# Two conditioned residual attention layers over eight sequences

A Trainium2 kernel in raw Bass, and a series of changes to it. Each change is traced through the code, then its result is given.

`cond_two_layers` runs layer 0 and then layer 1 over eight batches of 512 tokens; layer 1 works through 32 pairs of batch and head group with `att1`, `tail1` and `max1`. Python generators queue the instructions per engine with `put`, and `interleave` always resumes the generator whose position is lowest. Each `put` with a `sig` returns a tick, a semaphore and its count, and later instructions wait on ticks. `Ring` objects hand out SBUF tiles and PSUM banks together with the ticks of their last users. The matrix products of `product` split each operand into a high and a low part and accumulate in PSUM; in layer 1, exps go into the three `Pb` tiles, are summed into the tile of step 0 (`pk`), and `DEN` reduces that sum for the normalisation.

## The inputs

The reference program's inputs, by name, type and shape:

~~~text
x: float32 [8, 512, 512]
cond_2048: float32 [8, 1024]
mask_BxSx1_fk1: float32 [8, 512, 1]
mask_BxS_ff1: float32 [8, 512]
L0_cond_ln_w: float32 [512]
L0_cond_ln_b: float32 [512]
L0_cond_Wq: float32 [512, 512]
L0_cond_bq: float32 [512]
L0_cond_Wk: float32 [512, 512]
L0_cond_bk: float32 [512]
L0_cond_Wv: float32 [512, 512]
L0_cond_bv: float32 [512]
L0_cond_W_emb: float32 [1024, 1024]
L0_cond_b_emb: float32 [1024]
L0_cond_ln2_w: float32 [512]
L0_cond_ln2_b: float32 [512]
L0_cond_W_out: float32 [512, 512]
L0_cond_b_out: float32 [512]
L1_cond_norm_w: float32 [512]
L1_cond_norm_b: float32 [512]
L1_cond_q_w: float32 [512, 512]
L1_cond_q_b: float32 [512]
L1_cond_k_w: float32 [512, 512]
L1_cond_k_b: float32 [512]
L1_cond_v_w: float32 [512, 512]
L1_cond_v_b: float32 [512]
L1_cond_emb_w: float32 [1024, 1024]
L1_cond_emb_b: float32 [1024]
L1_cond_sb_norm_w: float32 [512]
L1_cond_sb_norm_b: float32 [512]
L1_cond_out_w: float32 [512, 512]
L1_cond_out_b: float32 [512]
~~~

## The kernel

This version passes the check below. Parts that the changes do not touch are left out, as marked.

~~~python
from contextlib import ExitStack
import concourse.bass as bass
from concourse import mybir
ALU = mybir.AluOpType
ACT = mybir.ActivationFunctionType
AX = mybir.AxisListType
F32 = mybir.dt.float32
FR = mybir.dt.float32r
B, T, D, TE = 8, 512, 512, 1024
NT = T // 128
NC = D // 128
EPS = 1e-5
NEG = 1000000.0
H0, H1 = 8, 16
NG = 4
RM, RX, RE = 96, 98, 100
class Counter:
    def __init__(self, handle):
        self.h, self.n = handle, 0
    def add(self, k):
        self.n += k
        return (self, self.n)
class Queues:
    def __init__(self, nc, ctx):
        self.nc, self.ctx, self.sems = nc, ctx, {}
        self.q = {e: [] for e in ("pe", "act", "dve", "pool", "sp")}
        self.seen = {e: {} for e in self.q}
    def sem(self, name):
        if name not in self.sems:
            self.sems[name] = Counter(self.ctx.enter_context(self.nc.semaphore("s_" + name)))
        return self.sems[name]
    def put(self, eng, fn, waits=(), sig=None):
        need = []
        for w in flat(waits):
            if self.seen[eng].get(w[0], 0) < w[1]:
                self.seen[eng][w[0]] = w[1]
                need.append(w)
        s = self.sem(sig) if sig else None
        step = 16 if eng == "sp" else 1
        self.q[eng].append((fn, need, s, step))
        return s.add(step) if s else None
    def run(self, eng, e):
        for fn, need, s, step in self.q[eng]:
            for c, v in need:
                e.wait_ge(c.h, v)
            ins = fn(e)
            if s:
                ins.then_inc(s.h, step)
def flat(ws):
    for w in ws:
        if w is None:
            continue
        if isinstance(w, tuple):
            yield w
        else:
            yield from flat(w)
def raw32(ap):
    return ap.bitcast(F32) if ap.dtype == FR else ap
class Ring:
    def __init__(self, bufs):
        self.bufs = bufs
        self.free = [(i, []) for i in range(len(bufs))]
    def take(self):
        assert self.free, "taken again before its readers were queued"
        i, w = self.free.pop(0)
        return i, self.bufs[i], w
    def release(self, i, *ticks):
        self.free.append((i, list(ticks)))
def interleave(*gens):
    live = [[g, (b - a) / total, a] for g, total, a, b in gens if g is not None]
    while live:
        it = min(live, key=lambda x: x[2])
        try:
            it[2] += next(it[0]) * it[1]
        except StopIteration:
            live.remove(it)
def chain(*gens):
    for g in gens:
        if g is not None:
            yield from g
def cond_two_layers(nc, A, out):
    ctx = ExitStack()
    with ctx:
        Q = Queues(nc, ctx)
        put = Q.put
        def sb(name, shape, dt=F32, c=ctx):
            return c.enter_context(nc.sbuf_tensor(name, shape, dt))
        md = nc.dram_tensor("mask_scratch", [2, B, T], F32, kind="Internal").ap()
        qkd = nc.dram_tensor("stack_scratch", [2, 2, 2, 128, T], F32, kind="Internal").ap()
        x1d = nc.dram_tensor("x1_scratch", [B, T, D], F32, kind="Internal").ap()
# ... lines 91 to 122 left out
        ET = sb("ET", [128, NC, T], c=c0)
# ... lines 124 to 146 left out
        vf = sb("vf", [128, NT, D], c=c1)
        Pb = Ring([sb(f"Pb{i}", [128, 4, T], c=c1) for i in range(3)])
        rd = sb("rd", [128, NT, NG, 4], c=c1)
        sel = sb("sel", [128, 36], c=c1)
        nx = sb("nx", [128, 2, 16], c=c1)
        nxh = sb("nxh", [16, 128], FR, c=c1)
        nxl = sb("nxl", [16, 128], FR, c=c1)
        ps = [ctx.enter_context(nc.psum_tensor(f"ps{i}", [128, 512], F32)) for i in range(8)]
        work = Ring([ps[0], ps[1]])
        aux = Ring([ps[2], ps[3], ps[4]])
        aux2 = Ring([ps[5], ps[6], ps[7]])
        sbank = Ring([ps[2], ps[3]])
        tbank = Ring([ps[4], ps[5]])
        PV, DEN = ps[6], ps[7]
        t_c = put("pool", lambda e: e.memset(ones[:], 1.0), sig="ones")
        t_c0 = put("pool", lambda e: e.memset(ident[:], 0.0), sig="const")
        t_id = put("pool", lambda e: e.affine_select(out=ident[:], in_=ident[:], compare_op=ALU.not_equal,
                                                     fill=1.0, base=0, pattern=[[-1, 128]],
                                                     channel_multiplier=1), [t_c0], sig="const")
        t_mh = put("pool", lambda e: e.memset(mhalf[:], -0.5), sig="const")
        def load(name, dst, src, waits=()):
            dst, src = raw32(dst), raw32(src)
            return put("sp", lambda e: e.dma_start(dst, src), waits, sig=name)
        t_mk = load("l_mk", mk[:], A["mk"])
        t_cT = load("l_cT", cT[:], A["cT"])
        t = put("act", lambda e: e.activation(cS[:], cT[:], ACT.Tanh, scale=0.5), [t_cT], "c_tanh")
        t2 = put("dve", lambda e: e.tensor_scalar(cU[:], cT[:], 0.5, None, ALU.mult), [t_cT], "c_half")
        t_cS = put("dve", lambda e: e.scalar_tensor_tensor(out=cS[:], in0=cS[:], scalar=1.0, in1=cU[:],
                                                           op0=ALU.add, op1=ALU.mult), [t, t2], "c_silu")
        state = {"mod": [], "lnb": [], "cols": [], "bv": [], "bo": [], "bq": [], "bk": [], "w": {},
                 "lnb_use": []}
        wfree = {n: [] for n in "qkvo"}
        yfree = {"yb": [], "sT": [], "t": [], "s": []}
        stored = {}
        def prep_cols(L):
            t = load(f"l_cols{L}", cols[:, 0:16], A[f"cols{L}"], [state["cols"]])
            i, lb, lw = vt.take()
            for c in range(NC):
                tl = put("dve", lambda e, c=c: e.tensor_scalar(lb[:, c * 128:(c + 1) * 128], ident[:], 0.0,
                                                               cols[:, 4 + c:5 + c], ALU.mult, ALU.add),
                         [t, t_id, lw], "lnb_b")
            state["cols_in"], state["lnb_in"] = t, tl
            state["lnb"] = [i, lb]
            state["cols"], state["lnb_use"] = [tl], []
        def prep_cols_end():
            vt.release(state["lnb"][0], *state["lnb_use"])
        def prep_w(L, n, bk=None):
            bk = bk or work
            fold = n != "o"
            i, bank, bw = bk.take() if fold else (None, None, [])
            for kt_ in range(NC):
                j, raw, rw = wr.take()
                tr = load(f"l_w{j}", raw[:], A[f"W{n}{L}"][kt_ * 128:(kt_ + 1) * 128, :], rw)
                sc = cols[:, kt_:kt_ + 1] if fold else 1.0
                hi, lo = Wh[n][:, kt_, :], Wl[n][:, kt_, :]
                th = put("act", lambda e, a=hi, r=raw, s=sc: e.activation(a, r[:], ACT.Identity, scale=s),
                         [tr, state["cols_in"], wfree[n]], f"w_hi")
                tl = put("dve", lambda e, a=lo, h=hi, r=raw, s=sc: e.scalar_tensor_tensor(
                    out=a, in0=r[:], scalar=s, in1=h.bitcast(F32), op0=ALU.mult, op1=ALU.subtract),
                    [tr, th, state["cols_in"], wfree[n]], "w_lo")
                if fold:
                    tm = put("pe", lambda e, k=kt_, r=raw, b_=bank, lb=state["lnb"][1]: e.matmul(
                        b_[:], lb[:, k * 128:(k + 1) * 128], r[:], start=(k == 0), stop=(k == NC - 1)),
                        [tr, state["lnb_in"], bw], "w_bias")
                    wr.release(j, th, tl, tm)
                else:
                    wr.release(j, th, tl)
                yield 1.0
            wfree[n] = []
            state["w"][n] = [th, tl]
            state["cols"] += [th, tl]
            if not fold:
                tb_ = load(f"l_bo", boB[:], A[f"bo{L}"].partition_broadcast(128), [state["bo"]])
                state["bo_in"], state["bo"] = tb_, []
                return
            state["lnb_use"] += [tm]
            dst = bvB if n == "v" else bqB
            if n == "v" or (n == "q" and L == 0):
                tb_ = load(f"l_b{n}", dst[:], A[f"b{n}{L}"].partition_broadcast(128), [state["b" + n]])
                ta = put("dve", lambda e, d=dst, b_=bank: e.tensor_tensor(d[:], b_[:], d[:], ALU.add),
                         [tb_, tm], "b_row")
                bk.release(i, ta)
                state["b" + n + "_in"], state["b" + n] = ta, []
            else:
                col = bqc if n == "q" else bkc
                j, raw, rw = wr.take()
                tb_ = load(f"l_w{j}", raw[:], A[f"b{n}{L}"].partition_broadcast(128), rw)
                ta = put("dve", lambda e, r=raw, b_=bank: e.tensor_tensor(r[:], b_[:], r[:], ALU.add),
                         [tb_, tm], "b_row")
                bk.release(i, ta)
                for c in range(NC):
                    td = put("dve", lambda e, r=raw, c=c: e.tensor_tensor(
                        r[:, c * 128:(c + 1) * 128], r[:, c * 128:(c + 1) * 128], ident[:], ALU.mult),
                        [ta, t_id], "b_diag")
                tc = put("dve", lambda e, r=raw, k=col: e.tensor_reduce(
                    k[:], r[:].rearrange("p (c n) -> p c n", c=NC), AX.X, ALU.add),
                    [td, state["b" + n]], "b_col")
                wr.release(j, tc)
                state["b" + n + "_in"], state["b" + n] = tc, []
            yield 1.0
        def prep_mod(L, bk=None):
            bk = bk or work
            for half in range(2):
                i, bank, bw = bk.take()
                for k in range(8):
                    j, raw, rw = wr.take()
                    tr = load(f"l_w{j}", raw[:], A[f"We{L}"][k * 128:(k + 1) * 128, half * 512:(half + 1) * 512], rw)
                    tm = put("pe", lambda e, k=k, r=raw, b_=bank: e.matmul(
                        b_[0:B, :], cS[:, k, :], r[:], start=(k == 0), stop=(k == 7)), [tr, t_cS, bw], "e_mm")
                    wr.release(j, tm)
                    yield 0.9
                j, raw, rw = wr.take()
                tb_ = load(f"l_w{j}", raw[0:B, :], A[f"be{L}"][half * 512:(half + 1) * 512].partition_broadcast(B), rw)
                ta = put("dve", lambda e, r=raw, b_=bank: e.tensor_tensor(r[0:B, :], b_[0:B, :], r[0:B, :], ALU.add),
                         [tb_, tm], "e_row")
                bk.release(i, ta)
                i, bank, bw = bk.take()
                for c in range(NC):
                    tt = put("pe", lambda e, c=c, r=raw, b_=bank: e.transpose(
                        b_[:, c * B:(c + 1) * B], r[0:B, c * 128:(c + 1) * 128], ident[0:B, 0:B]),
                        [ta, t_id, bw], "e_tr")
                wr.release(j, tt)
                src = bank[:, 0:NC * B].rearrange("p (c b) -> p c b", c=NC)
                if half == 0:
                    t1 = put("dve", lambda e, s=src: e.tensor_scalar(mod[:, 0], s, 1.0, 0.5, ALU.add, ALU.mult),
                             [tt, state["mod"]], "e_mod")
                    bk.release(i, t1)
                else:
                    for c in range(NC):
                        t2 = put("dve", lambda e, c=c, s=src: e.tensor_scalar(
                            mod[:, 1, c, :], s[:, c, :], 0.5, None, ALU.mult), [tt, state["mod"]], "e_mod")
                    bk.release(i, t2)
                    for c in range(NC):
                        t3 = put("dve", lambda e, c=c: e.scalar_tensor_tensor(
                            out=mod[:, 1, c, :], in0=mod[:, 0, c, :], scalar=cols[:, 12 + c:13 + c],
                            in1=mod[:, 1, c, :], op0=ALU.mult, op1=ALU.add), [t1, t2, state["cols_in"]], "e_mod")
                    for c in range(NC):
                        t3 = put("dve", lambda e, c=c: e.tensor_scalar(
                            mod[:, 0, c, :], mod[:, 0, c, :], cols[:, 8 + c:9 + c], None, ALU.mult),
                            [t3, state["cols_in"]], "e_mod")
                    state["mod_in"], state["mod"] = t3, []
                    state["cols"] += [t3]
                yield 0.9
# ... lines 290 to 311 left out
        def turn(bank, srcs, waits, name):
            for t, s in enumerate(srcs):
                r = put("pe", lambda e, t=t, s=s: e.transpose(bank[:, t * 128:(t + 1) * 128], s, ident[:]),
                        [waits, t_id], name)
            return r
        def product(bank, lh, ll, rh, rl, waits, name, kw=None):
            for k in range(NC):
                def f(e, k=k):
                    e.matmul(bank[:], lh(k), rh(k), start=(k == 0), stop=False)
                    e.matmul(bank[:], lh(k), rl(k), start=False, stop=False)
                    return e.matmul(bank[:], ll(k), rh(k), start=False, stop=(k == NC - 1))
                r = put("pe", f, [waits, kw[k]] if kw else waits, name)
                yield r
        xs = {"free": [], "T": None}
        def xbuf(L, b):
            return xin if L == 0 or b % 2 == 0 else vf
        def load_x(L, b, waits):
            src = A["x"] if L == 0 else x1d
            xs["in", L, b] = load(f"l_x{b % 2}", xbuf(L, b)[:],
                                  src[b].rearrange("(t p) d -> p t d", p=128), waits)
        def norm_x(L, b):
            buf = xbuf(L, b)
            xs["n", L, b] = norm(buf, buf, [xs["in", L, b]] * NT, [], "xn")
        def turn_x(L, b):
            buf = xbuf(L, b)
            xt = []
            for c in range(NC):
                i, bank, bw = work.take()
                tt = turn(bank, [buf[:, t, c * 128:(c + 1) * 128] for t in range(NT)], [xs["n", L, b], bw], "xn_tr")
                th = put("act", lambda e, c=c, b_=bank: e.copy(xTh[:, c, :], b_[:]), [tt, xs["free"]], "xT_hi")
                tl = put("dve", lambda e, c=c, b_=bank: e.tensor_tensor(
                    xTl[:, c, :], b_[:], xTh[:, c, :].bitcast(F32), ALU.subtract), [tt, th, xs["free"]], "xT_lo")
                work.release(i, th, tl)
                xt.append([th, tl])
                yield 0.8
            xs["turned", L, b] = [tt]
            xs["T"] = xt
            if L == 0 and b + 1 < B:
                load_x(0, b + 1, [tt])
        def channel_major(n, g):
            return (lambda k: Wh[n][:, k, g * 128:(g + 1) * 128], lambda k: Wl[n][:, k, g * 128:(g + 1) * 128],
                    lambda k: xTh[:, k, :], lambda k: xTl[:, k, :])
        def token_major(n, t):
            return (lambda k: xTh[:, k, t * 128:(t + 1) * 128], lambda k: xTl[:, k, t * 128:(t + 1) * 128],
                    lambda k: Wh[n][:, k, :], lambda k: Wl[n][:, k, :])
        ys = {}
        def norm_y(L, b, ty):
            ys["n"] = norm(yb, yb, ty, [], "yn")
        def silu_y(L, b):
            bk = aux2 if L == 0 else work
            ys["T"] = []
            xsrc = A["x"] if L == 0 else x1d
            for t in range(NT):
                j, xt, xw = wr.take()
                ys["x", t] = (j, xt, load(f"l_w{j}", xt[:], xsrc[b, t * 128:(t + 1) * 128, :], xw))
            for c in range(NC):
                i, bank, bw = bk.take()
                tt = turn(bank, [yb[:, t, c * 128:(c + 1) * 128] for t in range(NT)], [ys["n"], bw], "yn_tr")
                ta = put("act", lambda e, c=c, b_=bank: e.activation(
                    tb[:], b_[:], ACT.Tanh, scale=mod[:, 0, c, b:b + 1], bias=mod[:, 1, c, b:b + 1]),
                    [tt, state["mod_in"], yfree["t"]], "y_tanh")
                tu = put("dve", lambda e, c=c, b_=bank: e.tensor_scalar(
                    ub[:], b_[:], mod[:, 0, c, b:b + 1], mod[:, 1, c, b:b + 1], ALU.mult, ALU.add),
                    [tt, ta, state["mod_in"], yfree["s"]], "y_u")
                bk.release(i, ta, tu)
                tsf = put("dve", lambda e: e.scalar_tensor_tensor(out=ub[:], in0=tb[:], scalar=1.0, in1=ub[:],
                                                                 op0=ALU.add, op1=ALU.mult), [ta, tu], "y_s")
                yfree["t"] = [tsf]
                tsh = put("pool", lambda e, c=c: e.tensor_scalar(sTh[:, c, :], ub[:], 1.0, 0.0, ALU.mult, ALU.add),
                          [tsf, yfree["sT"]], "s_hi")
                tsl = put("pool", lambda e, c=c: e.tensor_tensor(sTl[:, c, :], ub[:], sTh[:, c, :].bitcast(F32),
                                                                 ALU.subtract), [tsf, tsh, yfree["sT"]], "s_lo")
                yfree["s"] = [tsl]
                ys["T"].append([tsh, tsl])
                yield 0.8
            yfree["yb"] = [tt]
            state["mod"] = [ta, tu]
        def out_y(L, b, tiles):
            bk = aux2 if L == 0 else work
            for t in tiles:
                j, xt, tx = ys["x", t]
                tx = put("pool", lambda e, x=xt: e.tensor_tensor(x[:], x[:], boB[:], ALU.add),
                         [tx, state["bo_in"]], "xb")
                i, bank, bw = bk.take()
                for tm in product(bank, lambda k, t=t: sTh[:, k, t * 128:(t + 1) * 128],
                                  lambda k, t=t: sTl[:, k, t * 128:(t + 1) * 128],
                                  lambda k: Wh["o"][:, k, :], lambda k: Wl["o"][:, k, :],
                                  [state["w"]["o"], bw], "o_mm", ys["T"]):
                    yield 0.65
                to = put("dve", lambda e, x=xt, b_=bank: e.tensor_tensor(x[:], b_[:], x[:], ALU.add), [tm, tx], "o_add")
                bk.release(i, to)
                dst = x1d if L == 0 else out
                tst = load(f"st{j}", dst[b, t * 128:(t + 1) * 128, :], xt[:], [to])
                wr.release(j, tst)
                stored.setdefault((L, b), []).append(tst)
            state["bo"] = [tx]
            yfree["sT"] = [tm]
            wfree["o"] = [tm]
# ... lines 410 to 413 left out
        t_as = put("dve", lambda e: e.memset(Ah[64:128, :, 129:130].bitcast(F32), 1.0), [za], sig="a_set")
        r0 = {}
        def k0(b):
            p = b % 2
            im, mrow_, mw = mB.take()
            tm_ = load("l_mB", mrow_[:], A["m0"][b].partition_broadcast(128), mw)
            tmb = put("dve", lambda e, m=mrow_: e.tensor_scalar(m[:], m[:], 1.0, NEG, ALU.subtract, ALU.mult), [tm_], "mB")
            for g in range(NC):
                i, bank, bw = work.take()
                for tm in product(bank, *channel_major("k", g), [state["w"]["k"], bw], "k_mm", xs["T"]):
                    yield 0.65
# ... lines 425 to 493 left out
        def state0(b):
# ... lines 495 to 497 left out
                def f(e, g=g, b_=bank):
                    n = slice(g * 128, (g + 1) * 128)
                    for t in range(NT):
                        e.matmul(b_[:, n], Eh[:, t, n], vh[:, t, n], start=(t == 0), stop=False)
                        e.matmul(b_[:, n], Eh[:, t, n], vl[:, t, n], start=False, stop=False)
                        r = e.matmul(b_[:, n], El[:, t, n], vh[:, t, n], start=False, stop=(t == NT - 1))
                    return r
# ... lines 505 to 524 left out
            f0["Aw"] = [tl2]
        def y0(b):
            held = None
            for g in range(NC + 1):
                nxt = None
                if g < NC:
                    i, bank, bw = aux.take()
                    tt = turn(bank, [eq[:, t, g * 128:(g + 1) * 128] for t in range(NT)], [r0["eq", b], bw], "q_tr")
                    jh, ah, wh_ = qh.take()
                    jl, al, wl_ = ql.take()
                    th = put("act", lambda e, a=ah, b_=bank: e.copy(a[:], b_[:]), [tt, wh_], "qT_hi")
                    tl = put("dve", lambda e, a=al, h=ah, b_=bank: e.tensor_tensor(
                        a[:], b_[:], h[:].bitcast(F32), ALU.subtract), [tt, th, wl_], "qT_lo")
                    aux.release(i, th, tl)
                    nxt = (g, jh, ah, jl, al, th, tl)
                    yield 0.8
                if held is not None:
                    hg, jh, ah, jl, al, th, tl = held
                    for half in range(2):
                        i, bank, bw = aux2.take()
                        def f(e, half=half, g=hg, b_=bank, ah=ah, al=al):
                            for u in range(2):
                                t = 2 * half + u
                                n, o = slice(t * 128, (t + 1) * 128), b_[:, u * 130:(u + 1) * 130]
                                e.matmul(o, ah[:, n], Ah[:, g, :], start=True, stop=False)
                                e.matmul(o, ah[:, n], Al[:, g, :], start=False, stop=False)
                                r = e.matmul(o, al[:, n], Ah[:, g, :], start=False, stop=True)
                            return r
                        tm = put("pe", f, [th, tl, r0["A", b], bw], "y_mm")
                        y3 = bank[:, 0:260].rearrange("p (u n) -> p u n", u=2)
                        tr = put("dve", lambda e, y3=y3: e.reciprocal(
                            yrc[:].rearrange("p (u h) -> p u h", u=2), y3[:, :, 128:130]),
                            [tm, f0.get("yrc", [])], "y_rc")
                        o4 = yb[:, 2 * half:2 * half + 2, hg * 128:(hg + 1) * 128]
                        ty = put("dve", lambda e, o4=o4, y3=y3: e.tensor_tensor(
                            o4.rearrange("p u (h d) -> p u h d", h=2),
                            y3[:, :, 0:128].rearrange("p u (h d) -> p u h d", h=2),
                            yrc[:].rearrange("p (u h) -> p u h", u=2).unsqueeze(3).to_broadcast([128, 2, 2, 64]),
                            ALU.mult), [tr, yfree["yb"]], "y_sc")
                        aux2.release(i, ty)
                        f0["yrc"] = [ty]
                        yield 0.45
                    qh.release(jh, tm)
                    ql.release(jl, tm)
                held = nxt
            f0["eq"] = [tt]
            f0["A"] = [tm]
            r0["y", b] = [ty] * NT
        s1 = {"stack": {0: [], 1: []}, "qsg": [], "ksg": [], "v": [], "Ps": [], "yT": [], "dT": [], "nx": {0: [], 1: []},
              "mr": [], "rd": [], "nxd": [], "pv": [], "den": []}
        r1 = {}
        mf = {}
        def begin1(after):
            im, mt_, mw = vt.take()
            mrow, mrh, mrl = mt_[0:B, :], sg["q"][0:B, 0, :], sg["q"][0:B, 1, :]
            tm_ = load("l_mr", mrow, A["m1"], mw)
            t1 = put("dve", lambda e: e.tensor_scalar(mrow, mrow, 1.0, NEG, ALU.subtract, ALU.mult), [tm_], "mr")
            t2 = put("act", lambda e: e.copy(mrh, mrow), [t1, after], "mr_hi")
            t3 = put("dve", lambda e: e.tensor_tensor(mrl, mrow, mrh.bitcast(F32), ALU.subtract),
                     [t1, t2, after], "mr_lo")
            mf["m"] = [load("l_mrs0", md[0], mrh, [t2]), load("l_mrs1", md[1], mrl, [t3])]
            s1["qsg"] = mf["m"]
            vt.release(im, t2, t3)
            for i in range(2):
                ta = put("dve", lambda e, i=i: e.memset(Qs[i][RM:RM + 32].bitcast(F32), 1.0), after, "st_set")
                tb_ = put("dve", lambda e, i=i: e.memset(Ks[i][RM:RM + 32].bitcast(F32), 1.0), after, "st_set")
                s1["stack"][i] = [ta, tb_]
            mf["after"] = after
        def v1(b, tiles=range(NT)):
            for t in tiles:
                i, bank, bw = work.take()
                for tm in product(bank, *token_major("v", t), [state["w"]["v"], bw], "v_mm", xs["T"]):
                    yield 0.65
                j, vb, vw = vt.take()
                ta = put("dve", lambda e, v=vb, b_=bank: e.tensor_tensor(v[:], b_[:], bvB[:], ALU.add),
                         [tm, state["bv_in"], vw], "v_add")
                work.release(i, ta)
                tv = put("pool", lambda e, v=vb, t=t: e.tensor_scalar(
                    xbuf(1, b)[:, t, :], v[:], mk[:, b, t:t + 1], 1.0, ALU.mult, ALU.mult),
                    [ta, t_mk1, xs["turned", 1, b], mf["after"]], "v_out")
                vt.release(j, tv)
            wfree["v"] = [tm]
            r1["v", b] = [tv]
        def qk1(b, g):
            par = (4 * b + g) % 2
            for n in "qk":
                col = bqc if n == "q" else bkc
                i, bank, bw = work.take()
                for tm in product(bank, *channel_major(n, g), [state["w"][n], bw], n + "_mm", xs["T"]):
                    yield 0.65
                hi, lo = sg[n][:, 0, :], sg[n][:, 1, :]
                th = put("act", lambda e, a=hi, b_=bank, c=col: e.activation(
                    a, b_[:], ACT.Identity, bias=c[:, g:g + 1]),
                    [tm, s1[n + "sg"], mf["after"], state["b" + n + "_in"]], n + "_hi")
                tl = put("dve", lambda e, a=lo, h=hi, b_=bank, c=col: e.scalar_tensor_tensor(
                    out=a, in0=b_[:], scalar=c[:, g:g + 1], in1=h.bitcast(F32),
                    op0=ALU.add, op1=ALU.subtract), [tm, th, s1[n + "sg"], mf["after"]], n + "_lo")
                work.release(i, th, tl)
                ts = load(f"stq_{n}{par}", qkd[par, "qk".index(n)].rearrange("s p n -> p s n"), sg[n][:],
                          [th, tl, r1.get(("ld", n, par))])
                s1[n + "sg"] = [ts]
                r1[n, b, g] = ts
            if g == NG - 1:
                xs["free"] = [tm]
        def stack1(b, g):
            par = (4 * b + g) % 2
            free = [s1["stack"][par], mf["after"]]
            r1["stack", b, g] = []
            for n, S, rows in (("q", Qs[par], (0, 0, 1)), ("k", Ks[par], (0, 1, 0))):
                for r, p in enumerate(rows):
                    td = load(f"stk{n}{par}", S[32 * r:32 * r + 32, :, :],
                              qkd[par, "qk".index(n), p].rearrange("(j r) n -> r j n", r=32),
                              [r1[n, b, g], free])
                r1["ld", n, par] = [td]
                r1["stack", b, g].append(td)
            if g < 2:
                td = load(f"stm{par}", Ks[par][RM:RM + 2, :, :],
                          md[:, b, :].unsqueeze(1).to_broadcast([2, 4, T]), [mf["m"], free])
                r1["stack", b, g].append(td)
        def max1(b, g):
            par = (4 * b + g) % 2
            for j in range(4):
                for t in range(NT):
                    i, bank, bw = sbank.take()
                    tm = put("pe", lambda e, j=j, t=t, b_=bank: e.matmul(
                        b_[:], Qs[par][0:RX, j, t * 128:(t + 1) * 128], Ks[par][0:RX, j, :], start=True, stop=True),
                        [r1["stack", b, g], bw], "S")
                    tx = put("dve", lambda e, j=j, t=t, b_=bank: e.tensor_reduce(
                        nx[:, par, j * NT + t:j * NT + t + 1], b_[:], AX.X, ALU.max, negate=True),
                        [tm, s1["nx"][par], mf["after"]], "S_max")
                    sbank.release(i, tx)
                    yield 0.216
            i, bank, bw = sbank.take()
            tt = put("pe", lambda e, b_=bank: e.transpose(b_[0:16, 0:128], nx[:, par, :], ident[:]), [tx, bw], "nx_tr")
            th = put("act", lambda e, b_=bank: e.copy(nxh[:], b_[0:16, 0:128]), [tt, s1["nxd"]], "nx_hi")
            tl = put("dve", lambda e, b_=bank: e.tensor_tensor(
                nxl[:], b_[0:16, 0:128], nxh[:].bitcast(F32), ALU.subtract),
                [tt, th, s1["nxd"]], "nx_lo")
            sbank.release(i, th, tl)
            s1["nx"][par] = [tt]
            for r, src in ((RX, nxh), (RX + 1, nxl)):
                td = load(f"nxd{par}", Qs[par][r:r + 1, :, :].rearrange("p j (t n) -> p (j t) n", t=NT),
                          src[:], [th, tl, tm])
            s1["nxd"] = [td]
            r1["nx", b, g] = [td]
        def att1(b, g, after_st):
            par = (4 * b + g) % 2
            prev = None
            def pv(m, pb, te):
                def f(e, m=m, pb=pb):
                    for j in range(4):
                        h = 4 * g + j
                        r = e.matmul(PV[32 * j:32 * j + 32, :], xbuf(1, b)[:, m, h * 32:(h + 1) * 32], pb[:, j, :],
                                     start=(m == 0), stop=(m == NT - 1))
                    return r
                return put("pe", f, [te, r1["v", b], s1["pv"]], "PV")
            tps = None
            for m in range(NT + 1):
                if m < NT:
                    ip, pb, pw = Pb.take()
                    te = []
                    for j in range(4):
                        i, bank, bw = tbank.take()
                        tm = put("pe", lambda e, j=j, m=m, b_=bank: e.matmul(
                            b_[:], Ks[par][0:RE, j, m * 128:(m + 1) * 128], Qs[par][0:RE, j, :], start=True, stop=True),
                            [r1["nx", b, g], bw], "ST")
                        te.append(put("act", lambda e, j=j, b_=bank, pb=pb: e.activation(
                            pb[:, j, :], b_[:], ACT.Exp), [tm, pw, mf["after"]], "P"))
                        tbank.release(i, te[-1])
                        yield 0.216
                    if m == NT - 1:
                        s1["stack"][par] = [tm]
                        if after_st is not None:
                            after_st()
                if prev is not None:
                    pm, pip, ppb, pte = prev
                    tpv = pv(pm, ppb, pte)
                    yield 1.1
                    if pm == 0:
                        ik, pk, tk = pip, ppb, tpv
                    else:
                        eng = "dve" if pm == 1 else "pool"
                        for j in range(4):
                            tps = put(eng, lambda e, j=j, a=pk, c=ppb: e.tensor_tensor(
                                a[:, j, :], a[:, j, :], c[:, j, :], ALU.add), [pte, tk, tps], f"Ps_{eng}")
                        Pb.release(pip, tpv, tps)
                if m < NT:
                    prev = (m, ip, pb, te)
            iy, yT, yw = vt.take()
            tcy = put("act", lambda e: e.copy(yT[:], PV[:]), [tpv, yw], "yT")
            if g == NG - 1 and b + 2 < B:
                load_x(1, b + 2, [tpv, stored[0, b + 2]])
            r1["tail", b, g] = (iy, yT, tcy, tps, ik, pk)
        def tail1(b, g):
            iy, yT, tcy, tps, ik, pk = r1["tail", b, g]
            ta = turn(PV, [yT[:, t * 128:(t + 1) * 128] for t in range(NT)], [tcy], "y1_tr")
            vt.release(iy, ta)
            ty = put("act", lambda e: e.copy(yb[:, :, g * 128:(g + 1) * 128],
                                             PV[:].rearrange("p (t n) -> p t n", t=NT)), [ta, yfree["yb"]], "y1")
            s1["pv"] = [ty]
            yield 1.2
            def f(e):
                for j in range(4):
                    r = e.matmul(DEN[32 * j:32 * j + 32, :], sel[:, 4 - g:36 - g], pk[:, j, :],
                                 start=(g == 0), stop=(g == NG - 1))
                return r
            td = put("pe", f, [tps, s1["den"], t_sel], "den")
            Pb.release(ik, td)
            yield 1.1
            if g == NG - 1:
                idt, dT, dw = vt.take()
                tcd = put("act", lambda e: e.copy(dT[:], DEN[:]), [td, dw], "dT")
                yield 1.0
                tb_ = turn(DEN, [dT[:, t * 128:(t + 1) * 128] for t in range(NT)], [tcd], "d1_tr")
                vt.release(idt, tb_)
                tr = put("dve", lambda e: e.reciprocal(
                    rd[:].rearrange("p t g j -> p t j g"),
                    DEN[:].rearrange("p (t j l) -> p t j l", t=NT, j=4)[:, :, :, 0:4]),
                    [tb_, s1["rd"], mf["after"]], "rd")
                s1["den"] = [tr]
                ys_ = []
                for t in range(NT):
                    ys_.append(put("dve", lambda e, t=t: e.tensor_tensor(
                        yb[:, t, :].rearrange("p (h l) -> p h l", h=H1),
                        yb[:, t, :].rearrange("p (h l) -> p h l", h=H1),
                        rd[:, t, :, :].rearrange("p g j -> p (g j)").unsqueeze(2).to_broadcast([128, H1, 32]),
                        ALU.mult), [ty, tr], "y1_sc"))
                s1["rd"] = [ys_[-1]]
                norm_y(1, b, ys_)
                yield 0.8
        def run(*gs):
            for _ in chain(*gs):
                pass
        load_x(0, 0, [])
        norm_x(0, 0)
        prep_cols(0)
        run(prep_w(0, "k"), turn_x(0, 0))
        for b in range(B):
            past, first = b >= 1, b == 0
            interleave((k0(b), 10.4, 0, 1), (y0(b - 1) if past else None, 6.8, 0.05, 1),
                       (chain(prep_w(0, "v", aux2), prep_w(0, "q", aux2)) if first else None, 10.0, 0.2, 1))
            if past:
                norm_y(0, b - 1, r0["y", b - 1])
            else:
                prep_cols_end()
            interleave((v0(b), 10.4, 0, 1), (turn_e0(b), 3.2, 0.3, 1),
                       (prep_w(0, "o", aux2) if first else None, 4.0, 0, 1))
            if b + 1 < B:
                norm_x(0, b + 1)
            interleave((q0(b), 10.4, 0, 1), (state0(b), 2.6, 0.2, 1),
                       (silu_y(0, b - 1) if past else None, 3.2, 0, 0.9),
                       (prep_mod(0, aux2) if first else None, 16.2, 0, 1))
            interleave((out_y(0, b - 1, range(NT)) if past else None, 10.4, 0, 1),
                       (turn_x(0, b + 1) if b + 1 < B else None, 3.2, 0, 0.9))
        t_mk1 = load("l_mk1", mk[:], A["mk1"], [r0["v", B - 1]])
        load_x(1, 0, [stored[0, 0], xs["turned", 0, B - 1]])
        norm_x(1, 0)
        prep_cols(1)
        interleave((chain(prep_w(1, "q"), prep_w(1, "k"), prep_w(1, "v")), 15.0, 0, 1), (y0(B - 1), 6.8, 0, 0.8))
        prep_cols_end()
        norm_y(0, B - 1, r0["y", B - 1])
        after = list(flat([f0["A"], f0["E"], f0["v"], f0["eq"], f0["ET"], f0["yrc"], f0["ks"][0], f0["ks"][1],
                           r0["krc", B - 1], f0["Aw"], state["bq"], state["bk"]]))
        t_sel = put("pool", lambda e: e.memset(sel[:], 0.0), after, "sel")
        t_sel = put("pool", lambda e: e.memset(sel[:, 4:5], 1.0), [t_sel], "sel")
        begin1(after)
        load_x(1, 1, [stored[0, 1], after])
        interleave((chain(turn_x(1, 0), qk1(0, 0)), 8.4, 0, 1), (silu_y(0, B - 1), 3.2, 0.4, 1))
        stack1(0, 0)
        interleave((chain(v1(0), qk1(0, 1)), 15.6, 0, 1), (out_y(0, B - 1, range(NT)), 10.4, 0.2, 1))
        stack1(0, 1)
        last_psum = [w for r in (aux, aux2) for _, w in r.free]
        for r in (sbank, tbank):
            r.free = [(i, last_psum) for i in range(2)]
        s1["pv"], s1["den"] = list(last_psum), list(last_psum)
        run(max1(0, 0))
        seq = [(b, g) for b in range(B) for g in range(NG)]
        for n, (b, g) in enumerate(seq):
            nx1 = seq[n + 1] if n + 1 < len(seq) else None
            nx2 = seq[n + 2] if n + 2 < len(seq) else None
            fill, cost = [], 0.1
            if nx2:
                fill.append(qk1(*nx2))
                cost += 5.2
            if b == 0 and g < 2:
                fill += [prep_w(1, "o")] if g == 0 else [prep_mod(1)]
                cost += 4.0 if g == 0 else 16.2
            if g == 0 and b >= 1:
                fill += [silu_y(1, b - 1), out_y(1, b - 1, range(0, 1))]
                cost += 5.8
            if g == 1 and b + 1 < B:
                fill += [turn_x(1, b + 1)]
                cost += 3.2
            if g in (1, 2) and b >= 1:
                fill += [out_y(1, b - 1, range(1, 2) if g == 1 else range(2, NT))]
                cost += 2.6 * g
            if g in (2, 3) and b + 1 < B:
                fill += [v1(b + 1, range(0, 1) if g == 2 else range(1, NT))]
                cost += 2.6 if g == 2 else 7.8
            if g == 0 and b + 1 < B:
                norm_x(1, b + 1)
            interleave((att1(b, g, (lambda: stack1(*nx2)) if nx2 else None), 7.8, 0.03, 1),
                       (tail1(*seq[n - 1]) if n else None, 2.3 if seq[n - 1][1] < NG - 1 else 4.1, 0, 0.3),
                       (max1(*nx1) if nx1 else None, 3.5, 0.1, 0.7),
                       (chain(*fill) if fill else None, cost, 0, 1 if len(fill) > 1 else 0.7))
        run(tail1(B - 1, NG - 1), silu_y(1, B - 1), out_y(1, B - 1, range(NT)))
        for j in range(4):
            c = Q.sem(f"st{j}")
            Q.q["sp"].append((lambda e: None, [(c, c.n)], None, 16))
        block = ctx.enter_context(nc.Block())
        @block.sync
        def _(e):
            Q.run("sp", e)
        @block.gpsimd
        def _(e):
            Q.run("pool", e)
        @block.scalar
        def _(e):
            Q.run("act", e)
        @block.vector
        def _(e):
            Q.run("dve", e)
        @block.tensor
        def _(e):
            Q.run("pe", e)
def kernel(**inputs):
# ... lines 851 to 855 left out
    def col(v):
        return v.reshape(NC, 128).T
    def mcol(m):
        return np.ascontiguousarray(m.reshape(B, NT, 128).transpose(2, 0, 1))
# ... lines 860 to 878 left out
    for n, v in a.items():
        v = np.ascontiguousarray(v)
        arrays["in_" + n] = v
        aps[n] = nc.dram_tensor("in_" + n, v.shape, mb.dt.from_np(v.dtype), kind="ExternalInput").ap()
    out = nc.dram_tensor("out_0", (B, T, D), mb.dt.float32, kind="ExternalOutput").ap()
# ... lines 884 to 887 left out
~~~

## The check

Each version is built for the chip and then run in the instruction-level simulator with its race detector on. The run must end, and the outputs must be finite and agree with the reference within bounds. A version can fail by a data race (a PSUM bank conflict among them), a semaphore race, a deadlock, NaN or inf, wrong values, a read of memory that it has not written, or a refusal by the build. The simulator fills memory that was never written with NaN and refuses most reads of bytes that still belong to an earlier tile.

## Change 1, to the kernel above

~~~diff
--- before.py
+++ after.py
@@ -714,15 +714,17 @@
             tcy = put("act", lambda e: e.copy(yT[:], PV[:]), [tpv, yw], "yT")
             if g == NG - 1 and b + 2 < B:
                 load_x(1, b + 2, [tpv, stored[0, b + 2]])
-            r1["tail", b, g] = (iy, yT, tcy, tps, ik, pk)
+            r1["tail", b, g] = (iy, yT, tcy, tk, ik, pk)
         def tail1(b, g):
             iy, yT, tcy, tps, ik, pk = r1["tail", b, g]
+            yield 0.2
             ta = turn(PV, [yT[:, t * 128:(t + 1) * 128] for t in range(NT)], [tcy], "y1_tr")
             vt.release(iy, ta)
+            yield 0.1
             ty = put("act", lambda e: e.copy(yb[:, :, g * 128:(g + 1) * 128],
                                              PV[:].rearrange("p (t n) -> p t n", t=NT)), [ta, yfree["yb"]], "y1")
             s1["pv"] = [ty]
-            yield 1.2
+            yield 0.9
             def f(e):
                 for j in range(4):
                     r = e.matmul(DEN[32 * j:32 * j + 32, :], sel[:, 4 - g:36 - g], pk[:, j, :],
~~~

The change puts `tk` instead of `tps` into the tuple that `att1` leaves for `tail1`, and splits the first wait of `tail1` into three yields. Two things are to be checked: whether the `DEN` matmul waits for every add that writes `pk`, and whether `tail1` queues its reads of `PV` and sets `s1["pv"]` before the next `att1` queues its first `PV` matmul.

In `att1`, `tk` is bound once, by `ik, pk, tk = pip, ppb, tpv`: the tick of the step-0 `PV` matmul, an instruction of the tensor engine itself. After it `pk` is rewritten by twelve adds, four on `dve` for step 1 and eight on `pool` for steps 2 and 3. The `DEN` matmul reads `pk[:, j, :]` behind `[tps, s1["den"], t_sel]`, and `tps` now carries `tk`, so that list names no add.

The other path runs through the next group's exps. Its step 0 refills the old step-2 tile behind `Ps_pool` 4; step 1 refills the old step-3 tile behind 8. `DEN` is queued at 1.2 · 0.3 / 2.3 = 0.157. The last score before it, at 0.137, takes its bank behind a step-0 exp, and its other wait, `r1["nx", b, g]`, was already met by the step-0 scores. The step-3 pool add on `pk[:, 0, :]`, the fifth, is therefore unordered against the first `DEN` matmul, which reads those bytes.

`s1["pv"]` is set at 0.3 · 0.3 / 2.3 = 0.039, and the next `att1` queues `PV` at 0.03 + 8 · 0.216 · 0.97 / 7.8 = 0.245. That order holds; the race on `pk` remains.

Verdict: it fails with a data race.

Result: the version failed with a data race.

~~~text
RaceCondition: Single-core race (core 0)
READ(Pb0) without proper synchronization with prior op WRITE(Pb0) which is Pool instruction #238, but this READ is only synchronized with Pool instructions through #237.
Prior Instruction I-1760 :  PL TensorTensor wait:S[s_Ps_pool]>=4 out=[dt.float32@Pb0_set:[[2048, 128], [1, 512]]] in=[dt.float32@Pb0_set:[[2048, 128], [1, 512]], dt.float32@Pb1_set:[[2048, 128], [1, 512]]] op=AluOpType.add  update:S[s_Ps_pool]++1
Current Instruction I-13999 :  PE Matmult wait:S[s_sel]>=2 out=[dt.float32@ps7_set:[[512, 32], [1, 512]]] in=[dt.float32@Pb0_set:[[2048, 128], [1, 512]], dt.float32@sel_set+4:[[36, 128], [1, 32]]] start_tensor_calc=True stop_tensor_calc=False tile_size=(128, 32) tile_position=(0, 0) 
~~~

## Change 2, to the kernel above

~~~diff
--- before.py
+++ after.py
@@ -778,18 +778,18 @@
                        (turn_x(0, b + 1) if b + 1 < B else None, 3.2, 0, 0.9))
         t_mk1 = load("l_mk1", mk[:], A["mk1"], [r0["v", B - 1]])
         load_x(1, 0, [stored[0, 0], xs["turned", 0, B - 1]])
-        norm_x(1, 0)
         prep_cols(1)
-        interleave((chain(prep_w(1, "q"), prep_w(1, "k"), prep_w(1, "v")), 15.0, 0, 1), (y0(B - 1), 6.8, 0, 0.8))
+        interleave((chain(prep_w(1, "q"), prep_w(1, "k"), prep_w(1, "v")), 15.0, 0, 1), (y0(B - 1), 6.8, 0, 0.6),
+                   (norm_x(1, 0), 3.0, 0.1, 0.5))
         prep_cols_end()
-        norm_y(0, B - 1, r0["y", B - 1])
         after = list(flat([f0["A"], f0["E"], f0["v"], f0["eq"], f0["ET"], f0["yrc"], f0["ks"][0], f0["ks"][1],
                            r0["krc", B - 1], f0["Aw"], state["bq"], state["bk"]]))
         t_sel = put("pool", lambda e: e.memset(sel[:], 0.0), after, "sel")
         t_sel = put("pool", lambda e: e.memset(sel[:, 4:5], 1.0), [t_sel], "sel")
         begin1(after)
         load_x(1, 1, [stored[0, 1], after])
-        interleave((chain(turn_x(1, 0), qk1(0, 0)), 8.4, 0, 1), (silu_y(0, B - 1), 3.2, 0.4, 1))
+        interleave((chain(turn_x(1, 0), qk1(0, 0)), 9.0, 0, 1),
+                   (chain(norm_y(0, B - 1, r0["y", B - 1]), silu_y(0, B - 1)), 6.2, 0, 1))
         stack1(0, 0)
         interleave((chain(v1(0), qk1(0, 1)), 15.6, 0, 1), (out_y(0, B - 1, range(NT)), 10.4, 0.2, 1))
         stack1(0, 1)
@@ -805,7 +805,7 @@
             fill, cost = [], 0.1
             if nx2:
                 fill.append(qk1(*nx2))
-                cost += 5.2
+                cost += 5.8
             if b == 0 and g < 2:
                 fill += [prep_w(1, "o")] if g == 0 else [prep_mod(1)]
                 cost += 4.0 if g == 0 else 16.2
@@ -821,12 +821,11 @@
             if g in (2, 3) and b + 1 < B:
                 fill += [v1(b + 1, range(0, 1) if g == 2 else range(1, NT))]
                 cost += 2.6 if g == 2 else 7.8
-            if g == 0 and b + 1 < B:
-                norm_x(1, b + 1)
             interleave((att1(b, g, (lambda: stack1(*nx2)) if nx2 else None), 7.8, 0.03, 1),
-                       (tail1(*seq[n - 1]) if n else None, 2.3 if seq[n - 1][1] < NG - 1 else 4.1, 0, 0.3),
+                       (tail1(*seq[n - 1]) if n else None, 2.3 if seq[n - 1][1] < NG - 1 else 7.1, 0, 0.3 if seq[n - 1][1] < NG - 1 else 0.4),
+                       (norm_x(1, b + 1) if g == 0 and b + 1 < B else None, 3.0, 0.2, 0.9),
                        (max1(*nx1) if nx1 else None, 3.5, 0.1, 0.7),
-                       (chain(*fill) if fill else None, cost, 0, 1 if len(fill) > 1 else 0.7))
+                       (chain(*fill) if fill else None, cost, 0, min(1, 0.7 * cost / 5.8)))
         run(tail1(B - 1, NG - 1), silu_y(1, B - 1), out_y(1, B - 1, range(NT)))
         for j in range(4):
             c = Q.sem(f"st{j}")
~~~

The change moves the calls of `norm_x` and `norm_y` around layer 1 into the arguments of `interleave` and `chain`, and alters several interleaving weights. Two things are to be checked: whether `xs["n", L, b]` and `ys["n"]` are set before `turn_x` and `silu_y` look them up, and whether `qk1` has set its `r1` entries when `att1` calls `stack1`.

`norm_x` and `norm_y` contain no `yield`, so a call runs the whole body and returns `None` while Python builds the arguments. `interleave` drops entries whose generator is `None`, and `chain` skips them. `xs["n", 1, 0]` is thus set before `y0(B - 1)` is interleaved, and `turn_x(1, 0)` runs one `interleave` later. `norm_y(0, B - 1, ...)` finds `r0["y", B - 1]`, because `y0` has been drained, and sets `ys["n"]` before `silu_y` is resumed.

In the loop `norm_x(1, b + 1)` runs at `g == 0` and `turn_x(1, b + 1)` joins `fill` at `g == 1`. `tail1` reaches `norm_y` after 3.3 units, at 3.3 · 0.4 / 7.1 = 0.186; `silu_y` starts behind `qk1`, at 5.2 / 11.7 = 0.444.

`qk1` yields 8 · 0.65 = 5.2 units. The fill advances by at most 0.7 / 5.8 = 0.1207 a unit, so both `r1` entries exist by 0.628. `att1` calls `after_st` after 16 · 0.216 + 2 · 1.1 = 5.656 units, at 0.03 + 5.656 · 0.97 / 7.8 = 0.733, which is later. `stack1(0, 0)` and `stack1(0, 1)` each follow a drained `interleave`.

Verdict: it passes the check.

Result: the version passed the check.

## Change 3, to the kernel above

~~~diff
--- before.py
+++ after.py
@@ -14,6 +14,7 @@
 H0, H1 = 8, 16
 NG = 4
 RM, RX, RE = 96, 98, 100
+ADD = (("dve",) * 4, ("pool",) * 4, ("pool", "dve", "pool", "dve"))
 class Counter:
     def __init__(self, handle):
         self.h, self.n = handle, 0
@@ -377,21 +378,23 @@
                 tsf = put("dve", lambda e: e.scalar_tensor_tensor(out=ub[:], in0=tb[:], scalar=1.0, in1=ub[:],
                                                                  op0=ALU.add, op1=ALU.mult), [ta, tu], "y_s")
                 yfree["t"] = [tsf]
-                tsh = put("pool", lambda e, c=c: e.tensor_scalar(sTh[:, c, :], ub[:], 1.0, 0.0, ALU.mult, ALU.add),
+                tsh = put("act", lambda e, c=c: e.copy(sTh[:, c, :], ub[:]),
                           [tsf, yfree["sT"]], "s_hi")
                 tsl = put("pool", lambda e, c=c: e.tensor_tensor(sTl[:, c, :], ub[:], sTh[:, c, :].bitcast(F32),
                                                                  ALU.subtract), [tsf, tsh, yfree["sT"]], "s_lo")
                 yfree["s"] = [tsl]
                 ys["T"].append([tsh, tsl])
                 yield 0.8
+                j, xt, tx = ys["x", c]
+                tx = put("pool", lambda e, x=xt: e.tensor_tensor(x[:], x[:], boB[:], ALU.add),
+                         [tx, state["bo_in"]], "xb")
+                ys["x", c] = (j, xt, tx)
             yfree["yb"] = [tt]
             state["mod"] = [ta, tu]
         def out_y(L, b, tiles):
             bk = aux2 if L == 0 else work
             for t in tiles:
                 j, xt, tx = ys["x", t]
-                tx = put("pool", lambda e, x=xt: e.tensor_tensor(x[:], x[:], boB[:], ALU.add),
-                         [tx, state["bo_in"]], "xb")
                 i, bank, bw = bk.take()
                 for tm in product(bank, lambda k, t=t: sTh[:, k, t * 128:(t + 1) * 128],
                                   lambda k, t=t: sTl[:, k, t * 128:(t + 1) * 128],
@@ -599,8 +602,8 @@
                 ta = put("dve", lambda e, v=vb, b_=bank: e.tensor_tensor(v[:], b_[:], bvB[:], ALU.add),
                          [tm, state["bv_in"], vw], "v_add")
                 work.release(i, ta)
-                tv = put("pool", lambda e, v=vb, t=t: e.tensor_scalar(
-                    xbuf(1, b)[:, t, :], v[:], mk[:, b, t:t + 1], 1.0, ALU.mult, ALU.mult),
+                tv = put("act", lambda e, v=vb, t=t: e.activation(
+                    xbuf(1, b)[:, t, :], v[:], ACT.Identity, scale=mk[:, b, t:t + 1]),
                     [ta, t_mk1, xs["turned", 1, b], mf["after"]], "v_out")
                 vt.release(j, tv)
             wfree["v"] = [tm]
@@ -678,7 +681,11 @@
                                      start=(m == 0), stop=(m == NT - 1))
                     return r
                 return put("pe", f, [te, r1["v", b], s1["pv"]], "PV")
-            tps = None
+            def add(j, m, acc, pb, pte, tk):
+                eng = ADD[m - 1][j]
+                return put(eng, lambda e: e.tensor_tensor(acc[:, j, :], acc[:, j, :], pb[:, j, :], ALU.add),
+                           [pte[j], tk[j]], f"Ps_{eng}")
+            tk = None
             for m in range(NT + 1):
                 if m < NT:
                     ip, pb, pw = Pb.take()
@@ -692,6 +699,8 @@
                             pb[:, j, :], b_[:], ACT.Exp), [tm, pw, mf["after"]], "P"))
                         tbank.release(i, te[-1])
                         yield 0.216
+                        if m >= 2:
+                            tk[j] = add(j, m - 1, pk, prev[2], prev[3], tk)
                     if m == NT - 1:
                         s1["stack"][par] = [tm]
                         if after_st is not None:
@@ -701,20 +710,19 @@
                     tpv = pv(pm, ppb, pte)
                     yield 1.1
                     if pm == 0:
-                        ik, pk, tk = pip, ppb, tpv
-                    else:
-                        eng = "dve" if pm == 1 else "pool"
-                        for j in range(4):
-                            tps = put(eng, lambda e, j=j, a=pk, c=ppb: e.tensor_tensor(
-                                a[:, j, :], a[:, j, :], c[:, j, :], ALU.add), [pte, tk, tps], f"Ps_{eng}")
-                        Pb.release(pip, tpv, tps)
+                        ik, pk, tk = pip, ppb, [tpv] * 4
+                    elif m < NT:
+                        Pb.release(pip, tpv, *tk)
                 if m < NT:
                     prev = (m, ip, pb, te)
+            for j in range(4):
+                tk[j] = add(j, NT - 1, pk, ppb, pte, tk)
+            Pb.release(pip, tpv, *tk)
             iy, yT, yw = vt.take()
             tcy = put("act", lambda e: e.copy(yT[:], PV[:]), [tpv, yw], "yT")
             if g == NG - 1 and b + 2 < B:
                 load_x(1, b + 2, [tpv, stored[0, b + 2]])
-            r1["tail", b, g] = (iy, yT, tcy, tps, ik, pk)
+            r1["tail", b, g] = (iy, yT, tcy, tk, ik, pk)
         def tail1(b, g):
             iy, yT, tcy, tps, ik, pk = r1["tail", b, g]
             ta = turn(PV, [yT[:, t * 128:(t + 1) * 128] for t in range(NT)], [tcy], "y1_tr")
~~~

The change moves the `s_hi` and `v_out` writes to the scalar engine, the `boB` add into `silu_y`, and the `Ps` adds of steps 1 and 2 into `att1`'s score loop and those of step 3 behind it, with one tick per `j`. Two things are to be checked: whether each add reads the `Pb` buffer and ticks of its own step, and whether each `Pb` buffer is released once, behind all its readers.

In the score loop of step `m >= 2`, `add` takes `prev[2]` and `prev[3]`, and `prev` was last set at the foot of iteration `m - 1`: that step's tile and its four exp ticks. Step 1 is added at `m == 2`, step 2 at `m == 3`, and step 3 after the loop, with `ppb` and `pte` unpacked at `m == 4`. Each add waits for `pte[j]` and `tk[j]`; `tk` starts as `[tpv] * 4`, the `PV` read of `pk`, then carries the previous add of the same `j`. `DEN` receives the whole list, so all four chains are covered.

`elif m < NT` releases steps 1 and 2 once each, behind `tpv` and their four adds. Step 3 is released once after its adds, and step 0 by `tail1` behind `td`. `tail1` does so by 1.2 · 0.3 / 2.3 = 0.157; the third take comes at 0.03 + 2.828 · 0.97 / 7.8 = 0.382.

`tsl` waits for `tsh`, so `yfree["s"]` covers both reads of `ub`. The `boB` add leaves its tick in `ys["x", c]`, and `r1["v", b]` holds the last `v_out` tick.

Verdict: it passes the check.

Result: the version passed the check.

## Change 4, on top of change 3

~~~diff
--- before.py
+++ after.py
@@ -700,7 +700,9 @@
                         tbank.release(i, te[-1])
                         yield 0.216
                         if m >= 2:
-                            tk[j] = add(j, m - 1, pk, prev[2], prev[3], tk)
+                            tk[j] = add(j, m - 1, pk, ppb, pte, tk)
+                    if m >= 2:
+                        Pb.release(pip, tpv, *tk)
                     if m == NT - 1:
                         s1["stack"][par] = [tm]
                         if after_st is not None:
~~~

The change makes the adds inside the score loop of `att1` take `ppb` and `pte` instead of `prev[2]` and `prev[3]`, and adds a `Pb.release` after them. Two things are to be checked: whether `ppb` and `pte` at that point belong to step `m - 1`, and whether every `Pb` buffer is released exactly once, after its last reader is queued.

`pm, pip, ppb, pte = prev` stands below the `j` loop, so inside the loop of step `m` these names still hold step `m - 2`. At `m == 2`, `ppb` is `pk` itself and the `dve` adds form `pk + pk`. At `m == 3` it is the tile of step 1, added by `pool`. `pip` lags in the same way.

In the first group, steps 0, 1 and 2 take `Pb0`, `Pb1` and `Pb2`, and the ring is empty. The new release at `m == 2` frees index 0, the accumulator, behind the step-0 `PV` and `Ps_dve` 4; `elif m < NT` then frees index 1. The take at `m == 3` pops index 0, so the step-3 exps overwrite `pk` behind `Ps_dve` 4. The pool add for `j = 0` writes the same `pk[:, 0, :]` behind `Ps_dve` 1 and a step-1 exp. Neither waits for the other: two unordered writes of `Pb0`.

Index 1 is released twice and index 0 three times, counting `tail1`. The doubled sum is a second fault, but it shows only when outputs are compared, while the race is met during the run.

Verdict: it fails with a data race.

Result: the version failed with a data race.

~~~text
RaceCondition: Single-core race (core 0)
WRITE(Pb0) without proper synchronization with prior op WRITE(Pb0) which is Pool instruction #198, but this WRITE is only synchronized with Pool instructions through #193.
Prior Instruction I-1702 :  PL TensorTensor wait:S[s_Ps_dve]>=1 out=[dt.float32@Pb0_set:[[2048, 128], [1, 512]]] in=[dt.float32@Pb0_set:[[2048, 128], [1, 512]], dt.float32@Pb1_set:[[2048, 128], [1, 512]]] op=AluOpType.add  update:S[s_Ps_pool]++1
Current Instruction I-3324 : ACT Activation wait:S[s_Ps_dve]>=4 out=[dt.float32@Pb0_set:[[2048, 128], [1, 512]]] in=[dt.float32@ps4_set:[[512, 128], [1, 512]], 0, 1, 0] func=ActivationFunctionType.Exp  update:S[s_P]++1
~~~

## Change 5, on top of change 3

~~~diff
--- before.py
+++ after.py
@@ -340,11 +340,12 @@
                 i, bank, bw = work.take()
                 tt = turn(bank, [buf[:, t, c * 128:(c + 1) * 128] for t in range(NT)], [xs["n", L, b], bw], "xn_tr")
                 th = put("act", lambda e, c=c, b_=bank: e.copy(xTh[:, c, :], b_[:]), [tt, xs["free"]], "xT_hi")
+                yield 0.3
                 tl = put("dve", lambda e, c=c, b_=bank: e.tensor_tensor(
                     xTl[:, c, :], b_[:], xTh[:, c, :].bitcast(F32), ALU.subtract), [tt, th, xs["free"]], "xT_lo")
                 work.release(i, th, tl)
                 xt.append([th, tl])
-                yield 0.8
+                yield 0.5
             xs["turned", L, b] = [tt]
             xs["T"] = xt
             if L == 0 and b + 1 < B:
@@ -371,6 +372,7 @@
                 ta = put("act", lambda e, c=c, b_=bank: e.activation(
                     tb[:], b_[:], ACT.Tanh, scale=mod[:, 0, c, b:b + 1], bias=mod[:, 1, c, b:b + 1]),
                     [tt, state["mod_in"], yfree["t"]], "y_tanh")
+                yield 0.3
                 tu = put("dve", lambda e, c=c, b_=bank: e.tensor_scalar(
                     ub[:], b_[:], mod[:, 0, c, b:b + 1], mod[:, 1, c, b:b + 1], ALU.mult, ALU.add),
                     [tt, ta, state["mod_in"], yfree["s"]], "y_u")
@@ -378,13 +380,14 @@
                 tsf = put("dve", lambda e: e.scalar_tensor_tensor(out=ub[:], in0=tb[:], scalar=1.0, in1=ub[:],
                                                                  op0=ALU.add, op1=ALU.mult), [ta, tu], "y_s")
                 yfree["t"] = [tsf]
+                yield 0.3
                 tsh = put("act", lambda e, c=c: e.copy(sTh[:, c, :], ub[:]),
                           [tsf, yfree["sT"]], "s_hi")
                 tsl = put("pool", lambda e, c=c: e.tensor_tensor(sTl[:, c, :], ub[:], sTh[:, c, :].bitcast(F32),
                                                                  ALU.subtract), [tsf, tsh, yfree["sT"]], "s_lo")
                 yfree["s"] = [tsl]
                 ys["T"].append([tsh, tsl])
-                yield 0.8
+                yield 0.2
                 j, xt, tx = ys["x", c]
                 tx = put("pool", lambda e, x=xt: e.tensor_tensor(x[:], x[:], boB[:], ALU.add),
                          [tx, state["bo_in"]], "xb")
@@ -602,6 +605,7 @@
                 ta = put("dve", lambda e, v=vb, b_=bank: e.tensor_tensor(v[:], b_[:], bvB[:], ALU.add),
                          [tm, state["bv_in"], vw], "v_add")
                 work.release(i, ta)
+                yield 0.2
                 tv = put("act", lambda e, v=vb, t=t: e.activation(
                     xbuf(1, b)[:, t, :], v[:], ACT.Identity, scale=mk[:, b, t:t + 1]),
                     [ta, t_mk1, xs["turned", 1, b], mf["after"]], "v_out")
@@ -619,6 +623,7 @@
                 th = put("act", lambda e, a=hi, b_=bank, c=col: e.activation(
                     a, b_[:], ACT.Identity, bias=c[:, g:g + 1]),
                     [tm, s1[n + "sg"], mf["after"], state["b" + n + "_in"]], n + "_hi")
+                yield 0.3
                 tl = put("dve", lambda e, a=lo, h=hi, b_=bank, c=col: e.scalar_tensor_tensor(
                     out=a, in0=b_[:], scalar=c[:, g:g + 1], in1=h.bitcast(F32),
                     op0=ALU.add, op1=ALU.subtract), [tm, th, s1[n + "sg"], mf["after"]], n + "_lo")
@@ -657,9 +662,11 @@
                         [tm, s1["nx"][par], mf["after"]], "S_max")
                     sbank.release(i, tx)
                     yield 0.216
+            yield 0.3
             i, bank, bw = sbank.take()
             tt = put("pe", lambda e, b_=bank: e.transpose(b_[0:16, 0:128], nx[:, par, :], ident[:]), [tx, bw], "nx_tr")
             th = put("act", lambda e, b_=bank: e.copy(nxh[:], b_[0:16, 0:128]), [tt, s1["nxd"]], "nx_hi")
+            yield 0.1
             tl = put("dve", lambda e, b_=bank: e.tensor_tensor(
                 nxl[:], b_[0:16, 0:128], nxh[:].bitcast(F32), ALU.subtract),
                 [tt, th, s1["nxd"]], "nx_lo")
@@ -725,12 +732,14 @@
             r1["tail", b, g] = (iy, yT, tcy, tk, ik, pk)
         def tail1(b, g):
             iy, yT, tcy, tps, ik, pk = r1["tail", b, g]
+            yield 0.2
             ta = turn(PV, [yT[:, t * 128:(t + 1) * 128] for t in range(NT)], [tcy], "y1_tr")
             vt.release(iy, ta)
+            yield 0.1
             ty = put("act", lambda e: e.copy(yb[:, :, g * 128:(g + 1) * 128],
                                              PV[:].rearrange("p (t n) -> p t n", t=NT)), [ta, yfree["yb"]], "y1")
             s1["pv"] = [ty]
-            yield 1.2
+            yield 0.9
             def f(e):
                 for j in range(4):
                     r = e.matmul(DEN[32 * j:32 * j + 32, :], sel[:, 4 - g:36 - g], pk[:, j, :],
@@ -813,7 +822,7 @@
             fill, cost = [], 0.1
             if nx2:
                 fill.append(qk1(*nx2))
-                cost += 5.2
+                cost += 5.8
             if b == 0 and g < 2:
                 fill += [prep_w(1, "o")] if g == 0 else [prep_mod(1)]
                 cost += 4.0 if g == 0 else 16.2
@@ -834,7 +843,7 @@
             interleave((att1(b, g, (lambda: stack1(*nx2)) if nx2 else None), 7.8, 0.03, 1),
                        (tail1(*seq[n - 1]) if n else None, 2.3 if seq[n - 1][1] < NG - 1 else 4.1, 0, 0.3),
                        (max1(*nx1) if nx1 else None, 3.5, 0.1, 0.7),
-                       (chain(*fill) if fill else None, cost, 0, 1 if len(fill) > 1 else 0.7))
+                       (chain(*fill) if fill else None, cost, 0, min(1, 0.7 * cost / 5.8)))
         run(tail1(B - 1, NG - 1), silu_y(1, B - 1), out_y(1, B - 1, range(NT)))
         for j in range(4):
             c = Q.sem(f"st{j}")
~~~

The change adds or splits yields in `turn_x`, `silu_y`, `v1`, `qk1`, `max1` and `tail1`, and adjusts the cost and span of the fill work. Two things are to be checked: whether `qk1` sets its `r1` entries before `att1` calls `stack1` for that group, and whether `tail1` sets `s1["pv"]` before the interleaved `att1` queues its first `PV` matmul.

`qk1` now yields 8 · 0.65 + 2 · 0.3 = 5.8 units before `r1[n, b, g] = ts` is set for `"k"`, and it is first in `fill`. The fill's span ends at `min(1, 0.7 * cost / 5.8)`, so one unit advances it by at most 0.7 / 5.8 = 0.1207, and both entries exist by 0.700. `att1` calls `after_st` after 16 · 0.216 + 2 · 1.1 = 5.656 units, at 0.03 + 5.656 · 0.97 / 7.8 = 0.733. `interleave` resumes the lowest position, so `stack1` finds both.

`tail1` sets `s1["pv"]` after 0.2 + 0.1 units: at 0.3 · 0.3 / 2.3 = 0.039, or at 0.022 where its cost is 4.1. The first `PV` matmul of `att1` is queued after eight yields of 0.216, at 0.245, and evaluates `s1["pv"]` then, so it waits for the `y1` copy out of `PV`.

The other new yields sit between instructions already tied by ticks: `tl` waits for `th`, `tu` for `ta`, `tsh` for `tsf`. In the main loop `turn_x`, `silu_y` and `qk1` share one `chain`, so one `work` bank is held across such a yield.

Verdict: it passes the check.

Result: the version passed the check.

## Change 6, on top of change 3

~~~diff
--- before.py
+++ after.py
@@ -385,10 +385,6 @@
                 yfree["s"] = [tsl]
                 ys["T"].append([tsh, tsl])
                 yield 0.8
-                j, xt, tx = ys["x", c]
-                tx = put("pool", lambda e, x=xt: e.tensor_tensor(x[:], x[:], boB[:], ALU.add),
-                         [tx, state["bo_in"]], "xb")
-                ys["x", c] = (j, xt, tx)
             yfree["yb"] = [tt]
             state["mod"] = [ta, tu]
         def out_y(L, b, tiles):
~~~

The change removes from `silu_y` the pool add of `boB` into the residual tile and the update of `ys["x", c]` that followed it. Two things are to be checked: whether each `xt` holds `boB` by the time `out_y` stores it, and whether the tick that `out_y` takes from `ys["x", t]` orders `o_add` behind the last write of `xt`.

In the version it starts from, `silu_y` loads `xt` from `xsrc`, adds `boB` on `pool`, and `out_y` adds the product. With the add gone, the writes of `xt` are two: the load, and `o_add`, which forms `b_[:] + x[:]`. The product does not bring the bias either. It multiplies `sTh` and `sTl` by `Wh["o"]` and `Wl["o"]`, and for `n == "o"` `prep_w` fills these from the raw weight with `sc` equal to 1.0, while the bias goes only into `boB`. `tst` thus stores `x + product`, short of `boB`, for 4 tiles of 8 batches in each of 2 layers. Layer 0 writes that to `x1d`, from which layer 1 takes both its input and its residual.

`ys["x", t]` now keeps the tick of the load, the last write of `xt` before `o_add`. `o_add` waits for `[tm, tx]`, the store waits for `to`, and `wr.release(j, tst)` holds the tile until the store is done. That chain orders every access of `xt`, so the fault is the value: the outputs lack the output bias of both layers.

Verdict: it gives wrong values.

Result: the version gave wrong values.

~~~text
output 0 (8, 512, 512): relative error 1.302e-01 (under 2e-2 is asked for); farthest at (2, 147, 487): -1.184484601020813 for -0.6636406779289246
~~~
